# A change to a kernel

A Trainium2 kernel in raw Bass. Each change is traced through the code before it is run; then its result is given, and at the end why.

## The inputs

The reference program's inputs, by name, type and shape:

~~~text
L0_attn_x: float32 [2, 1024, 128]
L0_attn_in_proj_w: float32 [512, 128]
L0_attn_conv_w: float32 [256, 1, 3]
L0_attn_conv_b: float32 [256]
L0_attn_x_proj_w: float32 [96, 256]
L0_attn_dt_proj_w: float32 [256, 64]
L0_attn_dt_proj_b: float32 [256]
L0_attn_D_param: float32 [256]
L0_attn_out_proj_w: float32 [128, 256]
L0_ffn_w_gate: float32 [352, 128]
L0_ffn_w_up: float32 [352, 128]
L0_ffn_w_down: float32 [128, 352]
L1_attn_W_kv_down: float32 [128, 128]
L1_attn_W_k_up: float32 [128, 128]
L1_attn_W_v_up: float32 [128, 128]
L1_attn_W_q: float32 [128, 128]
L1_attn_W_q_rope: float32 [128, 32]
L1_attn_W_k_rope: float32 [128, 32]
L1_attn_W_o: float32 [128, 128]
L1_ffn_w_up: float32 [512, 128]
L1_ffn_w_down: float32 [128, 512]
~~~

## The kernel

This version passes the check below. Parts that the changes do not touch are left out, as marked.

~~~python
import math
from contextlib import ExitStack
import concourse.bass as bass
from concourse import mybir
from concourse.alu_op_type import AluOpType as ALU
ACT = mybir.ActivationFunctionType
F32 = mybir.dt.float32
F16 = mybir.dt.float16
BF16 = mybir.dt.bfloat16
I32 = mybir.dt.int32
AX = mybir.AxisListType.X
P = 128
# ... lines 13 to 19 left out
ROPE, HD, NH, GH = 32, 8, 16, 4
SCORE_BANKS, MAX_BANKS, VALUE_BANK, SIDE_BANKS = (0, 1, 2), (3, 4), 5, (6, 7)
def attention_pieces(tiles):
    half = tiles // 2
    out = []
    for lo in (0, half):
        for kt in range(lo + half):
            first = max(kt, lo)
            out.append((kt, first * P, (lo + half - first) * P, lo // half))
    return out
def score_units(pieces):
    return [(p, list(range(h, h + BANK // w)))
            for p, (_, _, w, _) in enumerate(pieces) for h in range(0, GH, BANK // w)]
def maximum_units(tiles):
    out = []
    half = tiles // 2
    for part in (0, 1):
        for qt in range(half * part, tiles):
            first = half * P * part
            keys = min((qt + 1) * P - first, half * P)
            per = BANK // keys
            out += [(qt, list(range(h, h + per)), first, keys, part) for h in range(0, GH, per)]
    return out
def front_steps(b, tiles, cts):
    C = (0, 1)
    out = [("stats", "A", b, c) for c in C]
    for c in C:
        out += [("norm", "A", b, c), ("turn", "A", b, c)]
    if b == 0:
        out += [("mixer_weights",)]
    for ct in range(cts):
        out += [("xs", b, ct, c) for c in C]
    out += [("conv", b, ct) for ct in range(cts)]
    out += [("z", b, ct, c) for ct in range(cts) for c in C]
    out += [("logit", b, c) for c in C]
    if b == 0:
        out += [("fp4_quant", n) for n in range(3)]
    out += [("drive", b, ct) for ct in range(cts)]
    out += [("scan", b, ct) for ct in range(cts)]
    out += [("glu", b, ct) for ct in range(cts)]
    if b == 0:
        out += [("fp4_turn", n) for n in range(3)]
    out += [("skip", b, ct) for ct in range(cts)]
    out += [("mix", b, c) for c in C]
    out += [("stats", "B", b, c) for c in C]
    for c in C:
        out += [("norm", "B", b, c), ("qx", b, c, 0), ("qx", b, c, 1), ("turn", "B", b, c)]
    for j in range(tiles // 2 + 1):
        if j < tiles // 2:
            out += [("gu", b, 2 * j), ("gu", b, 2 * j + 1), ("qh", b, j, 0)]
        if j:
            out += [("hq", b, 2 * j - 2), ("hq", b, 2 * j - 1)]
        if j < tiles // 2:
            out += [("qh", b, j, 1)]
        if j:
            out += [("down", b, 2 * j - 2), ("down", b, 2 * j - 1)]
        if j < tiles // 2:
            out += [("qh", b, j, 2)]
    if b == 0:
        out += [("rope_weights",)]
    out += [("stats", "C", b, c) for c in C]
    for c in C:
        out += [("norm", "C", b, c), ("turn", "C", b, c)]
    for c in C:
        out += [("ckv", b, c), ("q", b, c), ("k", b, c), ("rope", b, c), ("rope_split", b, c), ("v", b, c)]
    return out
def ternary_steps(b, tiles):
    C = (0, 1)
    out = []
    if b == 0:
        out += [("ternary_alpha",)] + [("ternary_quant", k, part) for k in (0, 1) for part in (0, 1)]
    out += [("stats", "D", b, c) for c in C] + [("norm", "D", b, c) for c in C] + [("rms", b, c) for c in C]
    for c in C:
        out += [("rescale", b, c), ("turn", "D", b, c)]
    for n in range(tiles + 2):
        if n < tiles:
            out += [("up", b, n)]
        if 1 <= n <= tiles:
            out += [("hidden", b, n - 1)]
        if n >= 2:
            out += [("down2", b, n - 2)]
# ... lines 101 to 159 stand in the diff
        return [step + (0,), step + (1,)]
    if step[0] == "mixer_weights":
        return [step + (n,) for n in range(4)]
    if step[0] == "ternary_quant":
        return [step] if step[2] else []
    single = ("turn", "xs", "z", "logit", "mix", "hq", "down", "ckv", "q", "k", "rope", "v", "up", "hidden", "fp4_turn",
              "ternary_alpha", "attn_turn", "attn_out")
    return [step] if step[0] in single else []
def place_banks(steps, B):
    last = max(n for n, s in enumerate(steps) if s[0] == "weigh")
    first = min(n for n, s in enumerate(steps) if s[0] == "max")
    everything = tuple(range(8))
    bank, k = {}, 0
    for n, s in enumerate(steps):
        for u in filled_banks(s):
            ring = everything if n < first else SIDE_BANKS
            if n > last:
                ring = everything[:6]
            elif s[0] in ("up", "hidden") or (s[0] == "turn" and s[1] == "D"):
                ring = SIDE_BANKS[:1]
            bank[u] = ring[k % len(ring)]
            k += 1
    return bank
def two_layer_program(nc, x_in, in_proj_w, conv_w, conv_b, x_proj_w, dt_proj_w, dt_proj_b, D_param,
                      out_proj_w, w_gate, w_up4, w_down4, W_kv_down, W_k_up, W_v_up, W_q, W_q_rope,
                      W_k_rope, W_o, w_up, w_down, rotary, out):
    B, T, D = x_in.shape
    TB = T // P
    TH = TB // 2
    E = in_proj_w.shape[0] // 2
    CT = E // P
    R = dt_proj_w.shape[1]
    NI = w_gate.shape[0]
    F = w_up.shape[0]
    FT = F // P
    SCALE = 1.0 / math.sqrt(HD + ROPE)
    G = NH // GH
    KR = 3 * ROPE + 3 * HD
    VS = HD + 1
    PIECES = attention_pieces(TB)
    SCORES = score_units(PIECES)
    MAXIMA = maximum_units(TB)
    NP, NS, NM = len(PIECES), len(SCORES), len(MAXIMA)
    STEPS = schedule(B, TB, CT, G, PIECES, SCORES, NM)
    BANKS = place_banks(STEPS, B)
    KPARTS = [(k, min(P, NI - k)) for k in range(0, NI, P)]
    scores_until = lambda p: sum(u[0] <= p for u in SCORES)
    half_end = [max(p for p in range(NP) if PIECES[p][3] == h) for h in (0, 1)]
    assert T == 2 * BANK and D == P and len(KPARTS) == 3
# ... lines 209 to 215 stand in the diff
    def norm_seq(stage, b, c):
        return 2 * b + c if stage == "B" else 2 * B + 2 * b + c
    with ExitStack() as ctx:
        def sb(name, shape, dt=F32):
            return ctx.enter_context(nc.sbuf_tensor(name, shape, dt))
        def sem(name):
            return ctx.enter_context(nc.semaphore(name))
        bank = [ctx.enter_context(nc.psum_tensor(f"bank{i}", [P, BANK], F32)) for i in range(8)]
        x = sb("x", [P, B * TB, D])
        xn = [sb(f"xn{b}", [P, TB, D]) for b in range(B)]
        xT = [sb(f"xT{b}", [P, T]) for b in range(B)]
        ident = sb("ident", [P, P])
        identb = sb("identb", [P, P], BF16)
        mask_qk = sb("mask_qk", [P, P], BF16)
        mask_kq = sb("mask_kq", [P, P], BF16)
        zerob = sb("zerob", [P, P], BF16)
        zerof = sb("zerof", [P, P])
        meanmat = sb("meanmat", [P, P])
        onesmat = sb("onesmat", [P, P])
        half_neg = sb("half_neg", [P, TH])
        half_pos = sb("half_pos", [P, TH])
        probs = [sb(f"probs{i}", [P, GH, BANK]) for i in range(2)]
        raw = probs[0][:].rearrange("p h q -> p (h q)")
        in_raw = raw[:, 0:2 * E].rearrange("p (n d) -> p n d", d=D)
        out_raw = raw[:, 2 * E:3 * E]
        wgu_raw = raw[:, 3 * E:3 * E + 6 * D].rearrange("p (i n d) -> p i n d", i=2, d=D)
        wd_raw = raw[:, 3 * E + 6 * D:3 * E + 6 * D + NI]
        winT = sb("winT", [P, 2 * E])
        woutT = sb("woutT", [P, CT, D])
        cw = sb("cw", [P, CT, 3])
        cb = sb("cb", [P, CT])
        dpar = sb("dpar", [P, CT])
        dtb = sb("dtb", [P, CT])
        dtw = sb("dtw", [P, CT, R])
        xpw = sb("xpw", [R, E])
        meanw = sb("meanw", [R, 1])
        gbias = sb("gbias", [P, 1])
        ngbias = sb("ngbias", [P, 1])
        vrep = sb("vrep", [P, CT, P])
        xs = sb("xs", [P, CT, T + 2])
        xc = sb("xc", [P, CT, T])
        sz = sb("sz", [P, CT, T])
        gate = sb("gate", [P, T])
        ungate = sb("ungate", [P, T])
        drive = sb("drive", [P, CT, T])
# ... lines 261 to 268 left out
        binv = sb("binv", [P, QN // BLOCK])
        sgate = [sb(f"sgate{i}", [P, NI]) for i in range(2)]
        hprod = [sb(f"hprod{i}", [P, 2, NI]) for i in range(2)]
        hqT = [sb(f"hqT{i}", [P, 3, P]) for i in range(2)]
        wq = sb("wq", [P, D])
        wkd = sb("wkd", [P, D])
        wku = sb("wku", [P, D])
        wvu = sb("wvu", [P, D])
        wo = sb("wo", [P, D])
        wrope = sb("wrope", [P, 2, 2, ROPE])
        cossin = sb("cossin", [P, T])
        ckvT = sb("ckvT", [P, T])
        split = sb("split", [P, 4, T], F16)
        rsum = sb("rsum", [2 * ROPE, BANK])
        rot = sb("rot", [2 * ROPE, BANK])
        rsplit = [sb(f"rsplit{b}", [2 * ROPE, 2, T], F16) for b in range(B)]
        Qs = [sb(f"Qs{i}", [P, GH, T], F16) for i in range(2)]
        Ks = [sb(f"Ks{i}", [P, GH, T], F16) for i in range(2)]
        vaug = [sb(f"vaug{b}", [P, TB * NH * VS + 32]) for b in range(B)]
        mx = [sb(f"mx{i}", [P, GH, TB]) for i in range(2)]
        my = [sb(f"my{i}", [P, GH, TH]) for i in range(2)]
        negm = [sb(f"negm{i}", [GH * TB, P], F16) for i in range(2)]
        oT = [sb(f"oT{i}", [P, BANK]) for i in range(2)]
        rden = sb("rden", [P, TH, GH])
        wt_raw = [sb(f"wt_raw{k}", [P, F]) for k in range(2)]
        tern = sb("tern", [P, F])
        tneg = sb("tneg", [P, F])
        wupT = sb("wupT", [P, F])
        wdnT = sb("wdnT", [P, FT, D])
        hg = [xs[:, 0, i * F:(i + 1) * F] for i in range(2)]
        hT = [xs[:, 1, i * F:(i + 1) * F].rearrange("p (n k) -> p n k", k=P) for i in range(2)]
        junk = sb("junk", [P, F])
        asum = sb("asum", [P, 2])
        thr = sb("thr", [P, 4])
        ssq = sb("ssq", [P, TB])
        rms = sb("rms", [P, TB])
        rinv = sb("rinv", [P, TB])
        ss2 = sb("ss2", [P, TB])
        rms2 = sb("rms2", [P, TB])
        rinv2 = sb("rinv2", [P, TB])
        bst = [sb(f"bst{i}", [P, TH, 6]) for i in range(2)]
# ... lines 310 to 316 stand in the diff
        s_load = {n: sem("load_" + n) for n in n_load}
        (s_ident, s_ones, s_pad, s_stats, s_rstd, s_norm, s_xn, s_xnT, s_xT) = map(
            sem, ("ident", "ones", "pad", "stats", "rstd", "norm", "xn", "xnT", "xT"))
        (s_wprep, s_wcopied, s_vrep, s_xs, s_raw, s_xc, s_z, s_sz, s_logit, s_gates, s_drive, s_scan, s_glu, s_y, s_mix,
         s_x1) = map(sem, ("wprep", "wcopied", "vrep", "xs", "raw", "xc", "z", "sz", "logit", "gates", "drive", "scan",
                           "glu", "y", "mix", "x1"))
        (s_w4, s_w4T, s_w4c, s_gu, s_sg, s_hp, s_hq, s_hqT, s_hqc, s_dn, s_x2) = map(
            sem, ("w4", "w4T", "w4c", "gu", "sg", "hp", "hq", "hqT", "hqc", "dn", "x2"))
        (s_wrope, s_qps, s_qhi, s_qlo, s_kps, s_khi, s_klo, s_ckv, s_ckvT, s_rps, s_rturn, s_rope, s_vps, s_v, s_stored) = map(
            sem, ("wrope", "qps", "qhi", "qlo", "kps", "khi", "klo", "ckv", "ckvT", "rps", "rturn", "rope", "vps", "v", "stored"))
        s_slot = [sem(f"slot{i}") for i in range(2)]
        (s_mps, s_mx, s_m, s_mT, s_negm, s_mrow, s_sps, s_exp, s_pv, s_oT, s_ops, s_attn, s_aTps, s_aT, s_wops, s_x3) = map(
            sem, ("mps", "mx", "m", "mT", "negm", "mrow", "sps", "exp", "pv", "oT", "ops", "attn", "aTps", "aT", "wops", "x3"))
        (s_asum, s_alpha, s_thr, s_tern, s_tT, s_tc, s_ssq, s_rms, s_up, s_gelu, s_ss2, s_hTps, s_hT, s_dn2, s_rms2, s_x4,
         s_out) = map(sem, ("asum", "alpha", "thr", "tern", "ternT", "ternc", "ssq", "rms", "up", "gelu", "ss2", "hTps", "hT",
                            "dn2", "rms2", "x4", "out"))
        s_own = {e: sem("own_" + e) for e in ("dve", "act", "pool")}
        def linker(eng, name):
            n = [0]
            def link(ins):
                n[0] += 1
                ins.then_inc(s_own[name], 1)
                eng.wait_ge(s_own[name], n[0])
            return link
        def loaded(eng, name):
            eng.wait_ge(s_load[name], 16 * n_load[name])
        def run(parts):
            for name, *args in STEPS:
                if name in parts:
                    parts[name](*args)
        block = ctx.enter_context(nc.Block())
        @block.sync
        def _(sp):
            sp.dma_start(x[:, 0:TH, :], x_dram[:, 0:TH, :]).then_inc(s_load["x0"], 16)
            sp.dma_start(x[:, TH:TB, :], x_dram[:, TH:TB, :]).then_inc(s_load["x1"], 16)
            by_tile = lambda v: v.rearrange("(n p) -> p n", p=P)
            for dst, src in ((in_raw, in_proj_w.rearrange("(n p) d -> p n d", p=P)), (cw[:], conv_w.rearrange("(n p) a k -> p n (a k)", p=P)),
                             (cb[:], by_tile(conv_b)), (dpar[:], by_tile(D_param)), (dtb[:], by_tile(dt_proj_b)),
                             (dtw[:], dt_proj_w.rearrange("(n p) r -> p n r", p=P)), (xpw[:], x_proj_w[0:R, :]), (out_raw, out_proj_w)):
                sp.dma_start(dst, src, allow_slow_non_contiguous=True).then_inc(s_load["mixer"], 16)
            sp.wait_ge(s_pad, 1)
            for i, w in enumerate((w_gate, w_up4)):
                sp.dma_start(wgu_raw[:, i, 0:2, :], w[0:2 * P, :].rearrange("(n p) d -> p n d", p=P)).then_inc(s_load["fp4"], 16)
                sp.dma_start(wgu_raw[0:NI - 2 * P, i, 2, :], w[2 * P:NI, :]).then_inc(s_load["fp4"], 16)
            sp.dma_start(wd_raw, w_down4).then_inc(s_load["fp4"], 16)
            for dst, src in ((wq[:], W_q), (wkd[:], W_kv_down), (wku[:], W_k_up), (wvu[:], W_v_up), (wo[:], W_o), (cossin[:], rotary),
                             (wrope[:, 0, 0, :], W_q_rope), (wrope[:, 1, 0, :], W_k_rope)):
                sp.dma_start(dst, src).then_inc(s_load["att"], 16)
            sp.dma_start(x[:, TB:2 * TB, :], x_dram[:, TB:2 * TB, :]).then_inc(s_load["x2"], 16)
# ... lines 366 to 389 stand in the diff
            for i in range(B * G):
                if i == 0:
                    load_slot(1)
                sp.wait_ge(s_negm, i + 1)
                sp.dma_start(Qs[i % 2][KR:KR + 1, :, :], negm[i % 2][:]).then_inc(s_mrow, 16)
                if 1 <= i and i + 1 < B * G:
                    if (i + 1) % G == 0:
                        store_split((i + 1) // G)
                    load_slot(i + 1)
            for h in range(2 * B):
                sp.wait_ge(s_x4, h + 1)
                sp.dma_start(out_dram[:, h * TH:(h + 1) * TH, :], x[:, h * TH:(h + 1) * TH, :]).then_inc(s_out, 16)
            sp.wait_ge(s_out, 16 * 2 * B)
        @block.gpsimd
        def _(pool):
            link = linker(pool, "pool")
            nc.gpsimd.memset(zerof[:], 0.0)
            link(nc.gpsimd.memset(zerob[:], 0.0))
            nc.gpsimd.affine_select(out=ident[:], in_=zerof[:], compare_op=ALU.not_equal, fill=1.0, base=0,
                                    pattern=[[-1, P]], channel_multiplier=1).then_inc(s_ident, 1)
            nc.gpsimd.memset(half_neg[:], -0.5)
            nc.gpsimd.memset(half_pos[:], 0.5)
            nc.gpsimd.memset(meanmat[:], 1.0 / E)
            nc.gpsimd.memset(onesmat[:], 1.0)
            nc.gpsimd.memset(xs[:, :, 0:1], 0.0)
            link(nc.gpsimd.memset(xs[:, :, T + 1:T + 2], 0.0))
            link(nc.gpsimd.memset(wgu_raw[64:P, :, 2, :], 0.0))
            pool.sem_inc(s_pad, 1)
            def rest_of_constants():
                nc.gpsimd.affine_select(out=identb[:], in_=zerob[:], compare_op=ALU.not_equal, fill=1.0, base=0,
                                        pattern=[[-1, P]], channel_multiplier=1)
                nc.gpsimd.affine_select(out=mask_qk[:], in_=zerob[:], compare_op=ALU.is_ge, fill=MASKED, base=0,
                                        pattern=[[-1, P]], channel_multiplier=1)
                link(nc.gpsimd.affine_select(out=mask_kq[:], in_=zerob[:], compare_op=ALU.is_ge, fill=MASKED, base=0,
                                             pattern=[[1, P]], channel_multiplier=-1))
                for i in range(2):
                    link(nc.gpsimd.memset(Ks[i][96:P, :, :], 1.0))
                for b in range(B):
                    ins = nc.gpsimd.memset(vaug[b][:], 1.0)
                ins.then_inc(s_ones, 1)
            def stats(stage, b, c):
# ... lines 431 to 436 left out
            def turn(stage, b, c):
                if (stage, b, c) == ("A", 0, 1):
                    rest_of_constants()
            def rms_of(b, c):
                n = 2 * b + c
                v = rms[:, c * TH:(c + 1) * TH]
# ... lines 443 to 445 left out
            def finish(b, c):
# ... lines 447 to 450 left out
            def drive_of(b, ct):
# ... lines 452 to 455 left out
                nc.gpsimd.tensor_tensor(drive[:, ct, :], ungate[:], xc[:, ct, :], ALU.mult).then_inc(s_drive, 1)
            def glu(b, ct):
# ... lines 458 to 461 left out
                nc.gpsimd.tensor_tensor(drive[:, ct, :], drive[:, ct, :], sz[:, ct, :], ALU.mult).then_inc(s_glu, 1)
            run(dict(stats=stats, turn=turn, rms=rms_of, finish=finish, drive=drive_of, glu=glu))
        @block.scalar
        def _(act):
            def half(c):
                return slice(c * BANK, (c + 1) * BANK)
            def turn(stage, b, c):
                n = seq(stage, b, c)
                act.wait_ge(s_xnT, n + 1)
                nc.scalar.copy(xT[b][:, half(c)], bank[BANKS["turn", stage, b, c]][:]).then_inc(s_xT, 1)
# ... lines 472 to 481 left out
            def xs_of(b, ct, c):
                src = bank[BANKS["xs", b, ct, c]]
# ... lines 484 to 488 left out
                nc.scalar.copy(xs[:, ct, 1 + c * BANK:1 + (c + 1) * BANK], src[:]).then_inc(s_raw, 1)
            def z_of(b, ct, c):
                act.wait_ge(s_z, 4 * b + 2 * ct + c + 1)
                if b:
                    act.wait_ge(s_glu, CT * b)
                nc.scalar.activation(sz[:, ct, half(c)], bank[BANKS["z", b, ct, c]][:], ACT.Silu).then_inc(s_sz, 1)
            def logit(b, c):
                src = bank[BANKS["logit", b, c]]
                act.wait_ge(s_logit, 2 * b + c + 1)
                if b:
                    act.wait_ge(s_scan, CT * b)
                nc.scalar.activation(gate[:, half(c)], src[:], ACT.Sigmoid, bias=gbias[:])
                nc.scalar.activation(ungate[:, half(c)], src[:], ACT.Sigmoid, bias=ngbias[:], scale=-1.0).then_inc(s_gates, 1)
            def fp4_turn(n):
                src = bank[BANKS["fp4_turn", n]]
                act.wait_ge(s_w4T, n + 1)
                if n < 2:
                    nc.scalar.copy(wguT[:, n, :], src[:, 0:NI]).then_inc(s_w4c, 1)
                else:
                    nc.scalar.copy(wdT[:, 0:2, :], src[:, 0:2 * P].rearrange("p (n d) -> p n d", d=D))
                    nc.scalar.copy(wdT[0:NI - 2 * P, 2, :], src[0:NI - 2 * P, 2 * P:3 * P]).then_inc(s_w4c, 1)
            def gu(b, t):
                i = b * TB + t
                act.wait_ge(s_gu, i + 1)
                if i >= 2:
                    act.wait_ge(s_hp, i - 1)
                nc.scalar.activation(sgate[i % 2][:], bank[BANKS["gu", b, t, 0]][:, 0:NI], ACT.Silu).then_inc(s_sg, 1)
            def hq(b, t):
                i = b * TB + t
                src = bank[BANKS["hq", b, t]]
                act.wait_ge(s_hqT, i + 1)
                if i >= 2:
                    act.wait_ge(s_dn, i - 1)
                nc.scalar.copy(hqT[i % 2][:, 0:2, :], src[:, 0:2 * P].rearrange("p (n d) -> p n d", d=P))
                nc.scalar.copy(hqT[i % 2][0:NI - 2 * P, 2, :], src[0:NI - 2 * P, 2 * P:3 * P]).then_inc(s_hqc, 1)
            def ckv(b, c):
                act.wait_ge(s_ckv, 2 * b + c + 1)
                if b:
                    act.wait_ge(s_vps, 2 * b)
                nc.scalar.copy(ckvT[:, half(c)], bank[BANKS["ckv", b, c]][:]).then_inc(s_ckvT, 1)
            def high(name, ready, n, done):
# ... lines 530 to 536 stand in the diff
                act.wait_ge(s_vps, 2 * b + c + 1)
                act.wait_ge(s_ones, 1)
                dst = vaug[b][:, 0:TB * NH * VS].rearrange("p (k h c) -> p k h c", k=TB, c=VS)
                nc.scalar.copy(dst[:, c * TH:(c + 1) * TH, :, 0:HD],
                               bank[BANKS["v", b, c]][:].rearrange("p (k h d) -> p k h d", k=TH, d=HD)).then_inc(s_v, 1)
            def max_rows(i):
                act.wait_ge(s_mT, i + 1)
                if i >= 2:
                    act.wait_ge(s_mrow, 16 * (i - 1))
                nc.scalar.mul(negm[i % 2][:], bank[MAX_BANKS[0]][0:GH * TB, 0:P], -1.0).then_inc(s_negm, 1)
            def score(i, u):
                p, heads = SCORES[u]
                n = NP * i + p
                w = PIECES[p][2]
                act.wait_ge(s_sps, NS * i + u + 1)
                if n >= 2:
                    act.wait_ge(s_pv, n - 1)
                h0, nh = heads[0], len(heads)
                src = bank[SCORE_BANKS[(NS * i + u) % 3]][:, 0:nh * w].rearrange("p (h q) -> p h q", q=w)
                nc.scalar.activation(probs[n % 2][:, h0:h0 + nh, 0:w], src, ACT.Exp, scale=SCALE).then_inc(s_exp, 1)
            def take(i, h):
                act.wait_ge(s_pv, NP * i + half_end[h] + 1)
                if i >= 1:
                    act.wait_ge(s_ops, 2 * (i - 1) + h + 1)
                nc.scalar.copy(oT[h][:], bank[VALUE_BANK][:]).then_inc(s_oT, 1)
            def attn_turn(b, c):
                act.wait_ge(s_aTps, 2 * b + c + 1)
                nc.scalar.copy(xT[b][:, half(c)], bank[BANKS["attn_turn", b, c]][:]).then_inc(s_aT, 1)
            def ternary_alpha():
                act.wait_ge(s_alpha, 1)
                src = bank[BANKS["ternary_alpha",]]
                nc.scalar.mul(thr[:, 0:2], src[:, 0:2], 0.5 / (F * D))
                nc.scalar.mul(thr[:, 2:4], src[:, 0:2], -0.5 / (F * D)).then_inc(s_thr, 1)
            def ternary_quant(k, part):
                if part:
                    act.wait_ge(s_tT, k + 1)
                    src = bank[BANKS["ternary_quant", k, 1]]
                    nc.scalar.copy(wdnT[:].rearrange("p n d -> p (n d)") if k else wupT[:], src[:]).then_inc(s_tc, 1)
            def rms_of(b, c):
                act.wait_ge(s_norm, norm_seq("D", b, c) + 1)
                if b:
# ... lines 578 to 582 left out
            def up(b, t):
# ... lines 584 to 589 left out
                nc.scalar.activation(hg[i % 2], bank[BANKS["up", b, t]][:], ACT.Gelu).then_inc(s_gelu, 1)
# ... lines 591 to 594 left out
            run(dict(turn=turn, mixer_weights=mixer_weights, xs=xs_of, z=z_of, logit=logit, fp4_turn=fp4_turn, gu=gu, hq=hq,
                     ckv=ckv, q=high("q", s_qps, 0, s_qhi), k=high("k", s_kps, 2, s_khi), v=values, max_rows=max_rows,
                     score=score, take=take, attn_turn=attn_turn, ternary_alpha=ternary_alpha, ternary_quant=ternary_quant,
                     rms=rms_of, up=up))
        @block.vector
        def _(dve):
            link = linker(dve, "dve")
            xtiles = lambda b, c: x[:, b * TB + c * TH:b * TB + (c + 1) * TH, :]
            def stats(stage, b, c):
# ... lines 604 to 606 left out
                elif stage == "B":
# ... lines 608 to 618 left out
            def norm(stage, b, c):
# ... lines 620 to 631 left out
            def conv(b, ct):
                dve.wait_ge(s_raw, 4 * b + 2 * ct + 2)
                link(nc.vector.scalar_tensor_tensor(out=xc[:, ct, :], in0=xs[:, ct, 0:T], scalar=cw[:, ct, 0:1],
                                                    in1=xc[:, ct, :], op0=ALU.mult, op1=ALU.add))
                nc.vector.scalar_tensor_tensor(out=xc[:, ct, :], in0=xs[:, ct, 2:T + 2], scalar=cw[:, ct, 2:3],
                                               in1=xc[:, ct, :], op0=ALU.mult, op1=ALU.add).then_inc(s_xc, 1)
            def drive_of(b, ct):
# ... lines 639 to 642 left out
                nc.vector.tensor_tensor(drive[:, ct, :], ungate[:], xc[:, ct, :], ALU.mult).then_inc(s_drive, 1)
            def scan(b, ct):
                dve.wait_ge(s_drive, CT * b + ct + 1)
                nc.vector.tensor_tensor_scan(drive[:, ct, :], gate[:], drive[:, ct, :], 0.0, ALU.mult, ALU.add).then_inc(s_scan, 1)
            def glu(b, ct):
# ... lines 648 to 651 left out
                nc.vector.tensor_tensor(drive[:, ct, :], drive[:, ct, :], sz[:, ct, :], ALU.mult).then_inc(s_glu, 1)
            def skip(b, ct):
                dve.wait_ge(s_glu, CT * b + ct + 1)
                nc.vector.scalar_tensor_tensor(out=xc[:, ct, :], in0=xc[:, ct, :], scalar=dpar[:, ct:ct + 1],
                                               in1=drive[:, ct, :], op0=ALU.mult, op1=ALU.add).then_inc(s_y, 1)
            def residual(name, filled, done):
                def part(b, c):
                    dve.wait_ge(filled, 2 * b + c + 1)
                    v = xtiles(b, c)
                    nc.vector.tensor_tensor(v, v, bank[BANKS[name, b, c]][:].rearrange("p (n d) -> p n d", d=D), ALU.add).then_inc(done, 1)
                return part
# ... lines 663 to 672 left out
            def q_round(dst, n, done):
                link(nc.vector.tensor_tensor(qr[:, 0:n], qa[:, 0:n], qm[:, 0:n], ALU.add))
                link(nc.vector.tensor_tensor(qr[:, 0:n], qr[:, 0:n], qm[:, 0:n], ALU.subtract))
                nc.vector.tensor_tensor(blocks(dst), blocks(qr[:, 0:n]), spread_out(bscale, n), ALU.mult).then_inc(done, 1)
            def fp4_quant(n):
# ... lines 678 to 681 left out
                size = 3 * D if n < 2 else NI
                q_scale(v, size)
                q_step(size)
                q_round(v, size, s_w4)
                dve.wait_ge(s_w4, n + 1)
            def qx(b, c, part):
                v = xn[b][:, c * TH:(c + 1) * TH, :].rearrange("p n d -> p (n d)")
                n = seq("B", b, c)
                if part == 0:
                    dve.wait_ge(s_norm, norm_seq("B", b, c) + 1)
# ... lines 692 to 696 left out
            def gu(b, t):
# ... lines 698 to 702 left out
                nc.vector.tensor_tensor(hprod[j % 2][:, i % 2, :], sgate[i % 2][:], bank[BANKS["gu", b, t, 1]][:, 0:NI], ALU.mult).then_inc(s_hp, 1)
            def qh(b, j, part):
                J = b * TH + j
                v = hprod[J % 2][:].rearrange("p n d -> p (n d)")
                if part == 0:
                    dve.wait_ge(s_hp, 2 * J + 2)
                    q_scale(v, 2 * NI)
                elif part == 1:
# ... lines 711 to 714 left out
            def down(b, t):
                i = b * TB + t
                dve.wait_ge(s_dn, i + 1)
                nc.vector.tensor_tensor(x[:, i, :], x[:, i, :], bank[BANKS["down", b, t]][:, 0:D], ALU.add).then_inc(s_x2, 1)
            def rope_weights():
                loaded(dve, "att")
                h = ROPE // 2
                nc.vector.tensor_scalar(wrope[:, :, 1, 0:h], wrope[:, :, 0, h:ROPE], -1.0, None, ALU.mult)
                nc.vector.tensor_copy(wrope[:, :, 1, h:ROPE], wrope[:, :, 0, 0:h]).then_inc(s_wrope, 1)
            def low(name, n, high_done, done):
                def part(b, c):
                    h = slice(c * BANK, (c + 1) * BANK)
                    dve.wait_ge(high_done, 2 * b + c + 1)
                    nc.vector.tensor_tensor(split[:, n + 1, h], bank[BANKS[name, b, c]][:], split[:, n, h], ALU.subtract).then_inc(done, 1)
                return part
            H2 = 2 * ROPE
            def rope(b, c):
                h = slice(c * BANK, (c + 1) * BANK)
                src = bank[BANKS["rope", b, c]]
# ... lines 734 to 738 left out
            def rope_split(b, c):
# ... lines 740 to 742 left out
                link(nc.vector.tensor_copy(rsplit[b][:, 0, h], rsum[:]))
                nc.vector.tensor_tensor(rsplit[b][:, 1, h], rsum[:], rsplit[b][:, 0, h], ALU.subtract).then_inc(s_rope, 1)
            def maximum(i, j):
                qt, heads, _, keys, part = MAXIMA[j]
# ... lines 747 to 749 left out
                src = bank[MAX_BANKS[j % 2]][:, 0:len(heads) * keys].rearrange("p (h k) -> p h k", k=keys)
                h0, h1 = heads[0], heads[-1] + 1
                dst = my[i % 2][:, h0:h1, qt - TH] if part else mx[i % 2][:, h0:h1, qt]
                nc.vector.tensor_reduce(dst, src, AX, ALU.max).then_inc(s_mx, 1)
            def max_rows(i):
# ... lines 755 to 757 left out
            def ops(i, h):
                b, g = divmod(i, G)
                dve.wait_ge(s_ops, 2 * i + h + 1)
                o = bank[MAX_BANKS[h]][:].rearrange("p (n h c) -> p n h c", h=GH, c=32)
                link(nc.vector.reciprocal(rden[:], o[:, :, :, HD]))
                dst = xn[b][:, h * TH:(h + 1) * TH, GH * HD * g:GH * HD * (g + 1)].rearrange("p n (h c) -> p n h c", c=HD)
                nc.vector.tensor_tensor(dst, o[:, :, :, 0:HD], rden[:][:, :, :, None].broadcast_to((P, TH, GH, HD)),
                                        ALU.mult).then_inc(s_attn, 1)
                dve.wait_ge(s_attn, 2 * i + h + 1)
            def ternary_alpha():
# ... lines 768 to 771 left out
            def ternary_quant(k, part):
                w = wt_raw[k][:]
                if part == 0:
# ... lines 775 to 780 left out
            def rescale(b, c):
# ... lines 782 to 784 left out
                link(nc.vector.reciprocal(rinv[:, c * TH:(c + 1) * TH], rms[:, c * TH:(c + 1) * TH]))
# ... lines 786 to 788 left out
            def hidden(b, t):
# ... lines 790 to 793 left out
                nc.vector.tensor_copy(hT[i % 2], bank[BANKS["hidden", b, t]][:].rearrange("p (n k) -> p n k", k=P)).then_inc(s_hT, 1)
            def finish(b, c):
# ... lines 796 to 804 left out
            run(dict(stats=stats, norm=norm, mixer_weights=mixer_weights, conv=conv, drive=drive_of, scan=scan, glu=glu, skip=skip,
                     mix=residual("mix", s_mix, s_x1), fp4_quant=fp4_quant, qx=qx, gu=gu, qh=qh, down=down, rope_weights=rope_weights,
                     q=low("q", 0, s_qhi, s_qlo), k=low("k", 2, s_khi, s_klo), rope=rope, rope_split=rope_split, max=maximum,
                     max_rows=max_rows, ops=ops, attn_out=residual("attn_out", s_wops, s_x3), ternary_alpha=ternary_alpha,
                     ternary_quant=ternary_quant, rescale=rescale, hidden=hidden, finish=finish))
        @block.tensor
        def _(pe):
# ... lines 812 to 821 left out
            def turns(dst, srcs):
                for t, src in enumerate(srcs):
                    ins = nc.tensor.transpose(dst[:, t * P:(t + 1) * P], src, ident[:])
                return ins
            def turn(stage, b, c):
                n = seq(stage, b, c)
                pe.wait_ge(s_xn, n + 1)
                dst = claim(BANKS["turn", stage, b, c], s_xT, n + 1)
# ... lines 830 to 847 left out
            def in_proj(name, offset, filled, consumed):
                def part(b, ct, c):
# ... lines 850 to 854 left out
                return part
            def logit(b, c):
                pe.wait_ge(s_xc, CT * (b + 1))
                pe.wait_ge(s_vrep, 1)
                dst = claim(BANKS["logit", b, c], s_gates, 2 * b + c + 1)
# ... lines 860 to 862 left out
            def mix(b, c):
                pe.wait_ge(s_y, CT * (b + 1))
                pe.wait_ge(s_wcopied, 2)
                dst = claim(BANKS["mix", b, c], s_x1, 2 * b + c + 1)
# ... lines 867 to 871 left out
            def fp4_turn(n):
                pe.wait_ge(s_w4, n + 1)
                dst = claim(BANKS["fp4_turn", n], s_w4c, n + 1)
                for m, (k0, k) in enumerate(KPARTS):
# ... lines 876 to 880 left out
            def gu(b, t):
                i = b * TB + t
                pe.wait_ge(s_xT, seq("B", b, t // TH) + 1)
                pe.wait_ge(s_w4c, 2)
                for k in range(2):
                    dst = claim(BANKS["gu", b, t, k], s_hp, i + 1)
                    ins = mm(dst[:, 0:NI], xT[b][:, t * P:(t + 1) * P], wguT[:, k, :])
                ins.then_inc(s_gu, 1)
            def hq(b, t):
                i = b * TB + t
                pe.wait_ge(s_hq, i // 2 + 1)
                dst = claim(BANKS["hq", b, t], s_hqc, i + 1)
                for m, (k0, k) in enumerate(KPARTS):
                    ins = nc.tensor.transpose(dst[0:k, m * P:(m + 1) * P], hprod[i // 2 % 2][:, i % 2, k0:k0 + k], ident[:])
                ins.then_inc(s_hqT, 1)
            def down(b, t):
# ... lines 897 to 899 left out
                dst = claim(BANKS["down", b, t], s_x2, i + 1)
                for m, (k0, k) in enumerate(KPARTS):
                    ins = mm(dst[:, 0:D], hqT[i % 2][0:k, m, :], wdT[0:k, m, :], m == 0, m == 2)
                ins.then_inc(s_dn, 1)
            def project(name, weight, filled, consumed):
                def part(b, c):
# ... lines 906 to 914 left out
                return part
            def rope(b, c):
                pe.wait_ge(s_wrope, 1)
                pe.wait_ge(s_ckvT, 2 * b + c + 1)
                dst = claim(BANKS["rope", b, c], s_rturn, 2 * b + c + 1)
                for turned in range(2):
                    for k, src in enumerate((xT[b], ckvT)):
                        r = ROPE * (2 * turned + k)
                        ins = mm(dst[r:r + ROPE, :], wrope[:, k, turned, :], src[:, half(c)])
# ... lines 924 to 931 left out
            def maximum(i, j):
                s = i % 2
                qt, heads, k0, keys, _ = MAXIMA[j]
                if j == 0:
                    pe.wait_ge(s_slot[s], slot_dmas(i))
                dst = claim(MAX_BANKS[j % 2], s_mx, NM * i + j + 1)
                diag = k0 + keys == (qt + 1) * P
                for n, h in enumerate(heads):
                    o = dst[:, n * keys:(n + 1) * keys]
                    ins = mm(o, Qs[s][0:KR, h, qt * P:(qt + 1) * P], Ks[s][0:KR, h, k0:k0 + keys], True, not diag)
# ... lines 942 to 944 left out
            def max_rows(i):
                pe.wait_ge(s_m, i + 1)
                dst = claim(MAX_BANKS[0], s_negm, i + 1)
                nc.tensor.transpose(dst[0:GH * TB, 0:P], mx[i % 2][:].rearrange("p h t -> p (h t)"), ident[:]).then_inc(s_mT, 1)
            def score(i, u):
                s = i % 2
                p, heads = SCORES[u]
# ... lines 952 to 957 left out
                for m, h in enumerate(heads):
                    o = dst[:, m * w:(m + 1) * w]
                    ins = mm(o, Ks[s][0:KR + 1, h, kt * P:(kt + 1) * P], Qs[s][0:KR + 1, h, q0:q0 + w], True, not diag)
# ... lines 961 to 963 left out
            def weigh(i, p):
                b, g = divmod(i, G)
                kt, q0, w, h2 = PIECES[p]
                pe.wait_ge(s_exp, NS * i + scores_until(p))
                pe.wait_ge(s_v, 2 * b + kt // TH + 1)
                if kt == 0:
                    claim(VALUE_BANK, s_oT, 2 * i + h2 + 1)
                q = q0 - h2 * BANK
                for h in range(GH):
                    v0 = (kt * NH + GH * g + h) * VS
                    ins = mm(bank[VALUE_BANK][32 * h:32 * h + 32, q:q + w], vaug[b][:, v0:v0 + 32], probs[(NP * i + p) % 2][:, h, 0:w],
                             kt == 0, p == half_end[h2])
                ins.then_inc(s_pv, 1)
            def ops(i, h):
# ... lines 978 to 980 left out
            def attn_turn(b, c):
                pe.wait_ge(s_attn, 2 * G * (b + 1))
                dst = claim(BANKS["attn_turn", b, c], s_aT, 2 * b + c + 1)
                turns(dst, [xn[b][:, c * TH + t, :] for t in range(TH)]).then_inc(s_aTps, 1)
            def attn_out(b, c):
                pe.wait_ge(s_aT, 2 * b + c + 1)
                dst = claim(BANKS["attn_out", b, c], s_x3, 2 * b + c + 1)
# ... lines 988 to 991 left out
            def ternary_alpha():
                pe.wait_ge(s_asum, 1)
                dst = claim(BANKS["ternary_alpha",], s_thr, 1)
                mm(dst[:, 0:2], onesmat[:], asum[:]).then_inc(s_alpha, 1)
            def ternary_quant(k, part):
                if part:
                    pe.wait_ge(s_tern, k + 1)
                    dst = claim(BANKS["ternary_quant", k, 1], s_tc, k + 1)
                    turns(dst, [wt_raw[k][:, n * P:(n + 1) * P] for n in range(FT)]).then_inc(s_tT, 1)
            def up(b, t):
# ... lines 1002 to 1004 left out
                dst = claim(BANKS["up", b, t], s_gelu, i + 1)
                mm(dst[:], xT[b][:, t * P:(t + 1) * P], wupT[:]).then_inc(s_up, 1)
            def hidden(b, t):
                i = b * TB + t
                pe.wait_ge(s_gelu, i + 1)
                dst = claim(BANKS["hidden", b, t], s_hT, i + 1)
                turns(dst, [hg[i % 2][:, n * P:(n + 1) * P] for n in range(FT)]).then_inc(s_hTps, 1)
            def down2(b, t):
# ... lines 1013 to 1022 left out
            run(dict(turn=turn, mixer_weights=mixer_weights, xs=in_proj("xs", 0, s_xs, s_raw), z=in_proj("z", E, s_z, s_sz),
                     logit=logit, mix=mix, fp4_turn=fp4_turn, gu=gu, hq=hq, down=down, ckv=project("ckv", wkd, s_ckv, s_ckvT),
                     q=project("q", wq, s_qps, s_qlo), k=project("k", wku, s_kps, s_klo), rope=rope, v=values, max=maximum,
                     max_rows=max_rows, score=score, weigh=weigh, ops=ops, attn_turn=attn_turn, attn_out=attn_out,
                     ternary_alpha=ternary_alpha, ternary_quant=ternary_quant, up=up, hidden=hidden, down2=down2))
# ... lines 1028 to 1031 left out
def rotary_table(T):
    import numpy as np
    inv = np.float32(1.0) / np.float32(10000.0) ** (np.arange(0, ROPE, 2, dtype=np.float32) / np.float32(ROPE))
    freqs = np.outer(inv.astype(np.float32), np.arange(T, dtype=np.float32)).astype(np.float32)
    return np.concatenate([np.cos(freqs)] * 4 + [np.sin(freqs)] * 4, axis=0).astype(np.float32)
def kernel(**inputs):
# ... lines 1038 to 1042 left out
    for name in _INS:
        a = np.ascontiguousarray(inputs[name])
        arrays[name + "_dram"] = a
        args.append(nc.dram_tensor(name + "_dram", a.shape, mybir.dt.from_np(a.dtype), kind="ExternalInput").ap())
# ... lines 1047 to 1049 left out
    args.append(nc.dram_tensor("rotary_dram", table.shape, F32, kind="ExternalInput").ap())
    args.append(nc.dram_tensor("out_dram", shape, F32, kind="ExternalOutput").ap())
# ... lines 1052 to 1054 left out
~~~

## The check

Each version is built for the chip and then run in the instruction-level simulator with its race detector on. The run must end, and the outputs must be finite and agree with the reference within bounds. A version can fail by a data race, a semaphore race, a deadlock, NaN or inf, wrong values, a read of memory that it has not written, or a refusal by the build. The simulator fills memory that was never written with NaN and refuses most reads of bytes that still belong to an earlier tile.

## Change 1, to the kernel above

~~~diff
--- before.py
+++ after.py
@@ -101,59 +101,51 @@
             if (n - 1) % (tiles // 2) == 0:
                 out += [("finish", b, (n - 2) // (tiles // 2))]
     return out
-SHARE = (4, 4, 2, 2, 2, 2, 2, 2, 2, 2, 4, 4)
-MAX_FIRST, MAX_END = 2, 10
-def spread(steps, slots):
-    total = sum(SHARE[s % len(SHARE)] for s in slots)
-    put, done = {}, 0
-    for s in slots:
-        upto = done + SHARE[s % len(SHARE)]
-        put[s] = steps[len(steps) * done // total:len(steps) * upto // total]
-        done = upto
+LENGTHS = dict(stats=12, norm=9, turn=8, xs=12, conv=23, z=12, logit=13, drive=12, scan=12, glu=12, skip=12, mix=10, qx=16, gu=10,
+               qh=16, hq=6, down=5, ckv=9, q=9, k=9, v=6, rope=14, rope_split=12, rms=8, rescale=8, ternary_alpha=14,
+               ternary_quant=12, up=14, hidden=6, down2=9, finish=10)
+MAX_SPAN = (0.08, 0.88)
+FRONT_END, TERNARY_SPAN = -1.2, (0.4, 0.0)
+def spread(steps, first, end):
+    total = sum(LENGTHS[s[0]] for s in steps)
+    put, done = [], 0
+    for s in steps:
+        put.append((first + (end - first) * done / total, s))
+        done += LENGTHS[s[0]]
     return put
 def schedule(B, tiles, cts, groups, pieces, units, n_max):
     n = len(pieces)
     ends = [max(p for p in range(n) if pieces[p][3] == h) for h in (0, 1)]
-    out = front_steps(0, tiles, cts)
-    side = spread(front_steps(1, tiles, cts), range(n * groups))
-    side.update(spread(ternary_steps(0, tiles), range(n * (groups + 1) + 6, n * (2 * groups + 1))))
-    pending = None
-    def weigh():
-        nonlocal pending
-        if pending is not None:
-            out.append(("weigh",) + pending)
-            if pending[1] in ends:
-                out.append(("take", pending[0], ends.index(pending[1])))
-        pending = None
-    def attn_end(b):
-        return [("attn_turn", b, 0), ("attn_turn", b, 1)], [("attn_out", b, 0), ("attn_out", b, 1)]
-    for i in range(-1, B * groups):
-        more = i + 1 < B * groups
+    last = B * groups
+    put = spread(front_steps(1, tiles, cts), -1, groups + FRONT_END)
+    put += spread(ternary_steps(0, tiles), groups + TERNARY_SPAN[0], last + TERNARY_SPAN[1])
+    size = 2 * len(units)
+    for i in range(last):
+        at = 0
         for p in range(n):
-            if p == MAX_END and more:
-                out.append(("max_rows", i + 1))
-            if i >= 1 and p == 2:
-                out.append(("ops", i - 1, 1))
-            if i >= 1 and i % groups == 0 and p in (3, 4):
-                out += attn_end(i // groups - 1)[p - 3]
-            if i >= 0 and p == ends[0] + 3:
-                out.append(("ops", i, 0))
             mine = [u for u in range(len(units)) if units[u][0] == p]
-            work = side.get((i + 1) * n + p, [])
-            for k in (0, 1):
-                out += work[len(work) * k // 2:len(work) * (k + 1) // 2]
-                if i >= 0:
-                    out += [("score", i, u) for u in mine[len(mine) * k // 2:len(mine) * (k + 1) // 2]]
-                if more:
-                    lo, hi = (min(max(2 * p + k + e - 2 * MAX_FIRST, 0), 2 * (MAX_END - MAX_FIRST)) for e in (0, 1))
-                    out += [("max", i + 1, j) for j in range(*(n_max * v // (2 * (MAX_END - MAX_FIRST)) for v in (lo, hi)))]
-            weigh()
-            if i >= 0:
-                pending = (i, p)
-    weigh()
-    out.append(("ops", B * groups - 1, 1))
-    for part in attn_end(B - 1):
-        out += part
+            for u in mine:
+                put.append((i + at / size, ("score", i, u)))
+                at += 2
+            after = [u for u in range(len(units)) if units[u][0] == p + 1]
+            lag = i + (at + 2 * len(after) - 1) / size
+            put.append((lag, ("weigh", i, p)))
+            if p in ends:
+                h = ends.index(p)
+                put.append((lag, ("take", i, h)))
+                if i * 2 + h < 2 * last - 1:
+                    put.append((lag + 6 / size, ("ops", i, h)))
+        for j in range(n_max):
+            put.append((i - 1 + MAX_SPAN[0] + (MAX_SPAN[1] - MAX_SPAN[0]) * j / n_max, ("max", i, j)))
+        put.append((i - 1 + MAX_SPAN[1] + 0.01, ("max_rows", i)))
+    for b in range(B - 1):
+        for part in (0, 1):
+            put.append(((b + 1) * groups + 0.15 + 0.04 * part, ("attn_turn", b, part)))
+            put.append(((b + 1) * groups + 0.18 + 0.04 * part, ("attn_out", b, part)))
+    put.sort(key=lambda v: v[0])
+    out = front_steps(0, tiles, cts) + [v[1] for v in put]
+    out.append(("ops", last - 1, 1))
+    out += [(name, B - 1, part) for name in ("attn_turn", "attn_out") for part in (0, 1)]
     return out + ternary_steps(1, tiles)
 def filled_banks(step):
     if step[0] == "gu":
@@ -209,7 +201,7 @@
     def seq(stage, b, c):
         return 6 * b + 2 * "ABC".index(stage) + c if stage != "D" else 12 + 2 * b + c
     def slot_dmas(i):
-        loads = [12 if g % G < 2 else 6 for g in range(i % 2, i + 1, 2)]
+        loads = [8 if g % G < 2 else 2 for g in range(i % 2, i + 1, 2)]
         return 16 * sum(loads)
     def down_bank(b, c):
         return SIDE_BANKS[1] if b == 0 else SIDE_BANKS[c]
@@ -310,7 +302,7 @@
         mv = [sb(f"mv{i}", [P, TH, 2]) for i in range(2)]
         veps = [sb(f"veps{i}", [P, TH]) for i in range(2)]
         rstd = [sb(f"rstd{i}", [P, TH]) for i in range(2)]
-        scratch = nc.dram_tensor("split_scratch", (B, 4, P, T), F16, kind="Internal").ap()
+        scratch = nc.dram_tensor("split_scratch", (B, 2, NH, 3, HD, T), F16, kind="Internal").ap()
         x_dram = x_in.rearrange("b (n p) d -> p (b n) d", p=P)
         out_dram = out.rearrange("b (n p) d -> p (b n) d", p=P)
         n_load = {"x0": 1, "x1": 1, "x2": 1, "mixer": 8, "fp4": 5, "att": 8, "tern": 2}
@@ -366,24 +358,24 @@
             sp.dma_start(wt_raw[0][:].rearrange("p (n d) -> p n d", d=D), w_up.rearrange("(n p) d -> p n d", p=P)).then_inc(s_load["tern"], 16)
             sp.dma_start(wt_raw[1][:], w_down).then_inc(s_load["tern"], 16)
             def store_split(b):
-                for n, done in enumerate((s_qhi, s_qlo, s_khi, s_klo)):
+                for n, done, places in ((0, s_qhi, (0, 1)), (1, s_qlo, (2,)), (2, s_khi, (0, 2)), (3, s_klo, (1,))):
                     sp.wait_ge(done, 2 * b + 2)
-                    sp.dma_start(scratch[b, n], split[:, n, :]).then_inc(s_stored, 16)
+                    for k in places:
+                        sp.dma_start(scratch[b, n // 2, :, k], split[:, n, :]).then_inc(s_stored, 16)
             def load_slot(i):
                 b, g = divmod(i, G)
                 s = i % 2
-                sp.wait_ge(s_stored, 64 * (b + 1))
                 sp.wait_ge(s_rope, 2 * b + 2)
                 if i >= 2:
                     sp.wait_ge(s_sps, NS * (i - 1))
-                heads = [scratch[b, n].rearrange("(h d) t -> d h t", d=HD)[:, GH * g:GH * g + GH, :] for n in range(4)]
-                parts = ((Qs[s], rsplit[b][0:ROPE], heads[0:2], (0, 0, 1)), (Ks[s], rsplit[b][ROPE:2 * ROPE], heads[2:4], (0, 1, 0)))
-                for slot, rope, head, order in parts:
-                    for k, n in enumerate(order):
-                        if g < 2:
+                if g < 2:
+                    for slot, rope, order in ((Qs[s], rsplit[b][0:ROPE], (0, 0, 1)), (Ks[s], rsplit[b][ROPE:2 * ROPE], (0, 1, 0))):
+                        for k, n in enumerate(order):
                             sp.dma_start(slot[ROPE * k:ROPE * (k + 1), :, :], rope[:, n:n + 1, :].broadcast_to((ROPE, GH, T))).then_inc(s_slot[s], 16)
-                        r = 3 * ROPE + HD * k
-                        sp.dma_start(slot[r:r + HD, :, :], head[n]).then_inc(s_slot[s], 16)
+                sp.wait_ge(s_stored, 96 * (b + 1))
+                for k, slot in enumerate((Qs[s], Ks[s])):
+                    src = scratch[b, k].rearrange("h k d t -> (k d) h t")[:, GH * g:GH * g + GH, :]
+                    sp.dma_start(slot[3 * ROPE:KR, :, :], src).then_inc(s_slot[s], 16)
             sp.wait_ge(s_ones, 1)
             store_split(0)
             load_slot(0)
@@ -530,7 +522,7 @@
                 def part(b, c):
                     act.wait_ge(ready, 2 * b + c + 1)
                     if b:
-                        act.wait_ge(s_stored, 64 * b)
+                        act.wait_ge(s_stored, 96 * b)
                     nc.scalar.copy(split[:, n, half(c)], bank[BANKS[name, b, c]][:]).then_inc(done, 1)
                 return part
             def values(b, c):
~~~

### Trace

1. The hunks in order.
 - Scheduling: `SHARE` and slot lists give way to `LENGTHS`, `MAX_SPAN`, `FRONT_END`, `TERNARY_SPAN` and a list `put` of (position, step) pairs, sorted. This alters the one step order that every compute engine walks, and `place_banks` follows from it.
 - `slot_dmas`: 12 and 6 become 8 and 2 (`s_slot`).
 - `scratch`: (B, 4, P, T) becomes (B, 2, NH, 3, HD, T).
 - `store_split`, `load_slot`: six stores, two head loads per slot, the `s_stored` wait moved and made 96.
 - `high`: the `s_stored` wait becomes 96*b.

2. Sizes. T=1024, so TB=8, B=2, G=4, `last`=8. `PIECES` has 12 entries of widths 512, 384, 256, 128, then five of 512, then 384, 256, 128. Units per piece are 4,4,2,1,4,4,4,4,4,4,2,1, so NS=38 and `size`=76. `ends`=[3,11]. `MAXIMA` has 27+11=38 entries.

3. Does every spread step have a length? `front_steps(1)` omits the b==0 names `mixer_weights`, `fp4_quant`, `fp4_turn` and `rope_weights`. `ternary_steps(0)` emits alpha, quant, stats, norm, rms, rescale, turn, up, hidden, down2 and finish. All are keys of `LENGTHS`. The front total is 1000 and the ternary total is 404.

4. Weigh order. `lag = i + (at + 2 * len(after) - 1) / size`.
 - p=0: at=8, so 15/76, after score p=1 (last at 14/76) and before p=2 (16/76).
 - p=3: at=22, so 29/76. p=9: 70+4-1=73. p=10: 74+2-1=75. p=11: 76-1=75.
 - Can 10 and 11 swap? Both compute i+75/76 identically; `put.sort` is stable and 10 is appended first, then 11, then its take.
 - Activation of piece n waits `s_pv, n - 1`, that is weigh n-2. Weigh 9 at 73 precedes score 11 at 74, and weigh 11 precedes scores of i+1. No wait points forward.

5. Value bank. Take (i,0) sits at i+29/76, directly after weigh 3. Weigh 4, with kt==0, claims `VALUE_BANK` and is later. `take` waits `s_ops, 2 * (i - 1) + h + 1`: ops(i-1,1) is at i+5/76 and ops(i-1,0) earlier still, both before the take of their half. Could ops counts come out of order? The sequence is i+35/76, then i+1+5/76, then i+1+35/76, so `s_ops` and `s_attn` rise as numbered. Ops (7,1) is excluded by `i * 2 + h < 2 * last - 1` and appended once at the end.

6. Maxima against slots. Max(i,0) is at i-0.92, max(i,37) near i-0.14, max_rows(i) at i-0.11 and score(i,0) at i.
 - i=0: slot 0's load needs no step beyond front(0), which precedes `put`.
 - i=1: `load_slot(1)` needs only `s_rope`>=2 and `s_stored`>=96.
 - i=4: sync at loop 3 needs `s_negm`>=4 (position 2.89), then `store_split(1)` needs front(1)'s q and k, which end before 2.8, then `s_sps`>=38*3, the scores of i=2, all before 3.0. Max(4,0) at 3.08 comes later.
 - i=7: `load_slot(7)` needs 38*6, scores through i=5, before 6.0; max(7,0) is at 6.08.
 The row DMA of i follows `load_slot(i)` in sync order and is not needed by anything earlier than score(i). No cycle appears.

7. Side banks. Front(1) advances 3.8/1000 per unit length; its two stats steps fall at -1 and -0.954 and its first norm at -0.909. Max(0,0) at -0.92 sets `first`, so all of front(1)'s fills use banks 6 and 7. `gu` takes two successive ring entries, so its two halves get different banks.
 - Can something intrude on `down_bank(0, c)`, bank 7, while `down2` accumulates? attn_out(0,1) is at 4.22, ternary(0) starts at 4.4, and `up`, `hidden` and turn D are held to bank 6. Ternary alpha and quant fills precede `down2`.
 - Ternary(0)'s final finish is at 8 - 3.6*10/404 = 7.911, before the last weigh at 7.987, so none of it falls in the `n > last` ring. Ternary(1) then uses banks 0 to 5 beside its 6 and 7.
 The body of `claim` is left out; every printed call names bank, consumer semaphore and count, in the same order that the consumers walk.

8. Attention end of batch 0. ops(3,1) is at 4.066, giving `s_attn`=8. Attn_turn(0,0) at 4.15 waits `2 * G`=8. The order is now turn0 4.15, out0 4.18, turn1 4.19, out1 4.22. Out c waits `s_aT, 2 * b + c + 1`, and each turn writes its own half of `xT[0]`. This interleaving is consistent with the counts.

9. Sequence numbers that cross batches: `norm_seq` puts B of batch 1 at 2,3 and D of batch 0 at 4,5; `seq` puts D at 12 onward. Front(1) ends at 2.8, before 4.4. The alias `hg` over `xs` is first written after PE has run logit(1), which waits `s_xc` for both channel tiles, so PE's `up` cannot precede that conv.

10. Stores. Places: q high 0 and 1, q low 2, k high 0 and 2, k low 1. That is 2+1+2+1=6 DMAs, 96 per batch. All three places of both tensors are written before any read. The old orders were (0,0,1) for Q and (0,1,0) for K, so hi,hi,lo and hi,lo,hi match exactly.
 - Shapes: source [128,1024], destination [16,8,1024]. Is an unequal shape refused? `Qs[i % 2][KR:KR + 1, :, :]` from `negm`, [1,4,1024] from [32,128], shows that equal element counts suffice there. Partition h*8+d pairs with (h,d) in flat order. The SBUF side keeps partitions in dim 0; the Trainium skill's DMA page warns about SBUF patterns that step partitions in a later dim.

11. Loads. `"h k d t -> (k d) h t"`: stride of d is 1024 and of k is 8*1024, so the group merges, giving [24,16,1024] sliced to [24,4,1024]. Destination `slot[96:120]` is the same shape. Row 120 stays for the mask row in Qs and the ones in Ks; `s_ones` is waited for before any slot load.

12. Ordering of the new waits. The skill's DMA page says a dependent DMA needs the first one's full completion count. `s_stored >= 96 * (b + 1)` stands before the head loads, and all six increments are required. Rope loads moved ahead of it touch rows 0 to 95 and read `rsplit[b]`, guarded by `s_rope, 2 * b + 2`; slot reuse is guarded by `s_sps`. For g>=2 rope rows remain from i-2 of the same batch, with the same contents.
 - `high` for batch 1 waits 96 before rewriting `split`; `low` follows its `high_done`. Could batch 1's increments meet the 96 early? Its stores wait `s_qhi`>=4, which follows that wait.
 - Slot counts: six rope plus two head loads is 8, or 2 without rope. For i=4 the sum 8+2+8=18 gives 288, and 18 DMAs were issued on `s_slot[0]`.

13. Weighing. No count, position or layout fails in the printed lines. The riskiest new access is the head load from the rearranged scratch, closed by `sp.wait_ge(s_stored, 96 * (b + 1))`; the residual doubt is the unequal store shape and the hidden waits under the new order. The forecast is a pass.

Verdict before the run: it passes the check (chance of passing: 83 in 100).

### Result

The version passed the check.

## Why change 1 passed

A near version deadlocked:

~~~text
DeadlockException: Deadlock detected!
simulate(): machine quiescent with 17 timeline(s) still parked — deadlock:
  core 0 I-129: parked on SemWait { wait: SyncWait { sync_type: semaphore, id: 145, ant_name: Some("qhi"), wait_mode: sem_ge_imm, wait_value: Some(4), wait_reg: None }, receive_overhead_ns: 0 }
  core 0 I-2695: parked on SemWait { wait: SyncWait { sync_type: semaphore, id: 160, ant_name: Some("mps"), wait_mode: sem_ge_imm, wait_value: Some(153), wait_reg: None }, receive_overhead_ns: 11 }
[cut]
~~~

From that version to this one:

~~~diff
--- before.py
+++ after.py
@@ -106,5 +106,5 @@
                ternary_quant=12, up=14, hidden=6, down2=9, finish=10)
 MAX_SPAN = (0.08, 0.88)
-FRONT_END, TERNARY_SPAN = -0.35, (0.4, 0.0)
+FRONT_END, TERNARY_SPAN = -1.2, (0.4, 0.0)
 def spread(steps, first, end):
     total = sum(LENGTHS[s[0]] for s in steps)
~~~

The place most easily broken is where batch 1's front work meets maximum pass 4. On the tensor engine, `max` (4,0) waits `s_slot` through `pe.wait_ge(s_slot[s], slot_dmas(i))`. In sync order, `load_slot(4)` comes after `store_split(1)`, whose first wait is `s_qhi` >= 4, raised by the scalar copy of `q` (1,1). That copy needs the tensor engine's own `q` (1,1). The rule, from the code: every compute engine walks `STEPS`, so `q` (1,1) must stand before `max` (4,0).

`FRONT_END, TERNARY_SPAN = -1.2, (0.4, 0.0)` ensures it. The front lengths sum to 1000 and 950 precede `q` (1,1), so it sits at -1 + 3.8*0.95 = 2.61. `max` (4,0) sits at 3 + 0.08 = 3.08.

With -0.35 the front span is 4.65, and `q` (1,1) falls at 3.4175, after 3.08. The tensor engine waits for a slot whose store waits for work later in its own order. The message agrees: "qhi" at 4 is likely the sync queue in `store_split(1)` (I-129), and "mps" at 153 = 38*4 + 1 is likely the vector engine waiting for `max` (4,0) (I-2695). The message names no engine, and the remaining parked timelines are cut. The simulator pass settles nothing about the chip.

The trace in hindsight. The forecast was right. No step that bears on the verdict is found false; step 11 calls row 120 of `Qs` the mask row, but what the row DMA puts there is `negm`, the negated maxima. Step 6 decided it: it tied `load_slot(4)` to `store_split(1)`, placed front(1)'s `q` and `k` before 2.8 (their c=1 steps recount to 2.61 and 2.644) and `max` (4,0) at 3.08. This is the cycle in which the near version hung. Steps 5 and 7 leaned on the `claim` body, which is left out. Step 10 inferred from the `negm` row DMA that the store's unequal shapes of equal element count are accepted; the result settles that for this store in the build, and settles the unseen waits under this order for the simulator only.

To carry over. When a change re-times one step list that all compute engines walk, check that each producer feeding a DMA store and reload stands earlier in the list than the step on the same engine that waits for that reload. Compute both positions with the span constants.
